# A change to a kernel

A Trainium2 kernel in raw Bass. Each change is traced through the code before it is run; then its result is given, and at the end why.

## The inputs

From the reference program:

~~~python
kernel_name = 'mk_adaln_ffn_d1_seqx_r4_737d5c'
~~~

The reference program's inputs, by name, type and shape:

~~~text
x: float32 [8, 256, 512]
cond_2048: float32 [8, 512]
L0_cond_W_emb: float32 [512, 1024]
L0_cond_b_emb: float32 [1024]
L0_cond_g_norm: float32 [512]
L0_cond_W_qkv: float32 [512, 1536]
L0_cond_g_q: float32 [32]
L0_cond_g_k: float32 [32]
L0_cond_W_out: float32 [512, 512]
L0_ffn_down_w: float32 [512, 256]
L0_ffn_down_b: float32 [256]
L0_ffn_up_w: float32 [256, 512]
L0_ffn_up_b: float32 [512]
L0_ffn_router_w: float32 [512, 8]
L0_ffn_router_b: float32 [8]
L0_ffn_shared_w1: float32 [256, 256]
L0_ffn_shared_b1: float32 [256]
L0_ffn_shared_w2: float32 [256, 256]
L0_ffn_shared_b2: float32 [256]
L0_ffn_core_w: float32 [512, 512]
L0_ffn_core_b: float32 [512]
L0_ffn_e0_w1: float32 [256, 256]
L0_ffn_e0_b1: float32 [256]
L0_ffn_e0_w2: float32 [256, 256]
L0_ffn_e0_b2: float32 [256]
L0_ffn_e1_w1: float32 [256, 512]
L0_ffn_e1_b1: float32 [512]
L0_ffn_e1_w2: float32 [512, 256]
L0_ffn_e1_b2: float32 [256]
L0_ffn_e2_w1: float32 [256, 768]
L0_ffn_e2_b1: float32 [768]
L0_ffn_e2_w2: float32 [768, 256]
L0_ffn_e2_b2: float32 [256]
L0_ffn_e3_w1: float32 [256, 1024]
L0_ffn_e3_b1: float32 [1024]
L0_ffn_e3_w2: float32 [1024, 256]
L0_ffn_e3_b2: float32 [256]
L0_ffn_e4_w1: float32 [256, 256]
L0_ffn_e4_b1: float32 [256]
L0_ffn_e4_w2: float32 [256, 256]
L0_ffn_e4_b2: float32 [256]
L0_ffn_e5_w1: float32 [256, 512]
L0_ffn_e5_b1: float32 [512]
L0_ffn_e5_w2: float32 [512, 256]
L0_ffn_e5_b2: float32 [256]
L0_ffn_e6_w1: float32 [256, 768]
L0_ffn_e6_b1: float32 [768]
L0_ffn_e6_w2: float32 [768, 256]
L0_ffn_e6_b2: float32 [256]
L0_ffn_e7_w1: float32 [256, 1024]
L0_ffn_e7_b1: float32 [1024]
L0_ffn_e7_w2: float32 [1024, 256]
L0_ffn_e7_b2: float32 [256]
~~~

## The kernel

This version passes the check below. Parts that the changes do not touch are left out, as marked.

~~~python
from contextlib import ExitStack
import concourse.bass as bass
from concourse import mybir
ALU = mybir.AluOpType
ACT = mybir.ActivationFunctionType
AX = mybir.AxisListType
F32 = mybir.dt.float32
F32R = mybir.dt.float32r
BF16 = mybir.dt.bfloat16
I32 = mybir.dt.int32
U32 = mybir.dt.uint32
P = 128
HID = [256, 512, 768, 1024, 256, 512, 768, 1024]
HEADS = 16
# ... lines 15 to 19 left out
        self.sem, self.count = sem, 0
    def inc(self, ins, by=1):
# ... lines 22 to 24 left out
def adaln_moe_program(nc, a, out):
    x, cond = a["x"], a["cond"]
    NB, SEQ, D = x.shape
    L = a["up_w"].shape[0]
    E = len(HID)
    NT = NB * SEQ // P
    TB = SEQ // P
    KC = D // P
    LC = L // P
    DH = D // HEADS
    HG = 4
    LAG = 6
    NG = HEADS // HG
# ... lines 38 to 41 left out
    NEB = B0[E]
# ... lines 43 to 51 left out
    QW = 3 * DH
    assert SEQ == 256 and D == 512 and L == 256 and DH == 32 and TB == 2
    xt_dram = x.rearrange("b (t p) d -> p (b t) d", p=P)
# ... lines 55 to 58 left out
    NHALF = 2 * (NEB + 2)
    split_dram = nc.dram_tensor("split_scratch", [P, NHALF, 2, UNIT], F32).ap()
    with ExitStack() as top:
        def sbt(name, shape, dt=F32, ctx=top):
            return ctx.enter_context(nc.sbuf_tensor(name, shape, dt))
        def sem(name):
            return top.enter_context(nc.semaphore(name))
        bank = {n: top.enter_context(nc.psum_tensor("ps_" + n, [P, 512], F32))
                for n in ("mm", "t0", "t1", "s0", "s1", "a0", "a1", "pv")}
        b_t, b_s, b_a = (bank["t0"], bank["t1"]), (bank["s0"], bank["s1"]), (bank["a0"], bank["a1"])
        b_mm, b_pv = bank["mm"], bank["pv"]
        resid = sbt("resid", [P, NT, D])
        ident = sbt("ident", [P, P])
# ... lines 72 to 82 left out
        before = sbt("before", [P, P], BF16)
# ... lines 84 to 88 left out
        EARLY = 6
        SHARED_SLOT = EARLY - 1
        early = sbt("early", [P, EARLY * 4 * LC * BLK], F32R)
        ring_early = early[:].rearrange("p (r w s n) -> p r w s n", r=EARLY, w=2, s=2)
        d_misc, d_ws, d_early, d_we = sem("d_misc"), sem("d_ws"), sem("d_early"), [sem(f"d_we{e}") for e in range(E)]
# ... lines 94 to 97 left out
        def load_gh(eng, buf, q):
            for s in range(2):
                eng.dma_start(buf[:, s, :].rearrange("p (b n) -> p b n", b=QB).bitcast(F32),
                              ght_dram[:, q * QB:(q + 1) * QB, s, :]).then_inc(d_gh[q % 2], 16)
        ght_early = xt_or_ght[:].rearrange("p (s n) -> p s n", s=2)
        def load_slot(eng, ring_slot, k, done):
            eng.dma_start(ring_slot.rearrange("p w s n -> p (w s n)").bitcast(F32),
                          split_dram[:, 2 * k + 2:2 * k + 4, :, :].rearrange("p w s n -> p (w s n)")).then_inc(done, 16)
# ... lines 106 to 117 left out
            def step(ins):
                dve.wait_ge(v_step.sem, v_step.inc(ins))
# ... lines 120 to 137 left out
        with ExitStack() as ph:
            def sb(name, shape, dt=F32):
                return sbt(name, shape, dt, ph)
# ... lines 141 to 143 left out
            assert 2 * KC * 3 * D == EARLY * 4 * LC * BLK
            w_out = pair("w_out", [P, KC, D])
            w_core = pair("w_core", [P, KC, D])
            LE = L + E
# ... lines 148 to 157 stand in the diff
            v_tok = v_rows[:, :, 0:HEADS * VW].rearrange("p t (h w) -> p t h w", w=VW)
            o_tok = xs[:].rearrange("p (t d) -> p t d", d=D)
            top8 = sb("top8", [P, TB, 8])
            idx8 = sb("idx8", [P, TB, 8], U32)
# ... lines 162 to 168 stand in the diff
            rs_b = sb("rs_b", [P, 4 * HEADS])
# ... lines 170 to 173 left out
            condT = sb("condT", [P, KC, NB])
# ... lines 175 to 178 left out
            gqk = sb("gqk", [P, DH])
            gk_b = sb("gk_b", [P, DH])
            down_bias = sb("down_bias", [P, L])
            router_bias = sb("router_bias", [P, E])
# ... lines 183 to 221 stand in the diff
            e_yT, a_yhi, v_ylo, a_gy, a_gyhi, v_gylo = (
                sem("e_yT"), sem("a_yhi"), sem("v_ylo"), sem("a_gy"), sem("a_gyhi"), sem("v_gylo"))
            e_down, v_h, a_gh, v_logits = sem("e_down"), sem("v_h"), sem("a_gh"), sem("v_logits")
# ... lines 225 to 231 stand in the diff
            halves += [up_rows[:, c, :] for c in range(LC)]
            assert len(halves) == NHALF
            HALF_STEPS = [()] + [(1, 4, 7, 10, 13, 16, 19)] + [(1, 3, 6, 8, 11, 13, 16, 19)] * 2 + [(1, 4, 7, 10, 13, 16, 19)] * (NB - 5) + [()]
            half_at = {}
# ... lines 236 to 251 left out
            NPART = len(parts)
            down_bank = b_a[0], b_pv
            def chunk_bank(b, n):
                return (b_mm, b_pv, b_t[0], b_a[0], b_s[0], b_s[1])[n] if b == 0 else b_mm
            def stage_of(n):
                return stage[n]
            W_QKV_PARTS, W_OUT_PARTS, W_CORE_PARTS, W_DOWN_PARTS = KC, KC + 1, KC + 2, KC + 3
# ... lines 259 to 265 stand in the diff
                    sp.dma_start(emb_stage[c], a["w_emb"].rearrange("(c p) n -> p c n", p=P)[:, c, :]).then_inc(d_wemb[c], 16)
# ... lines 267 to 274 left out
                def load_part(n):
                    src, _, size = parts[n]
                    if n >= KC:
                        sp.wait_ge(v_wsplit.sem, (1, 3, 4)[n - KC])
                    dst = stage_of(n)[:, 0:size]
                    if len(src.shape) == 3:
# ... lines 281 to 287 stand in the diff
                    load_emb(c)
# ... lines 289 to 300 left out
                def load_half(u):
                    if u >= 2:
                        sp.wait_ge(v_half, u - 1)
                    sp.dma_start(half_src[:, u % 2, :], halves[u]).then_inc(d_half[u % 2], 16)
# ... lines 305 to 314 stand in the diff
                load_half(1)
                sp.dma_start(b1_col[:], a["e_b1"]).then_inc(d_misc, 16)
                sp.dma_start(sb1_col[:], a["s_b1"]).then_inc(d_misc, 16)
                sp.wait_ge(p_const, P_ZEROS)
# ... lines 319 to 340 stand in the diff
            @block.gpsimd
            def _(pool):
                pc.inc(pool.memset(ident[:], 0.0))
                pool.wait_ge(p_const, 1)
# ... lines 345 to 348 left out
                pool.wait_ge(p_const, 4)
                pc.inc(pool.affine_select(out=before[:], in_=ones[:], compare_op=ALU.is_gt, fill=0.0,
                                          base=0, pattern=[[1, P]], channel_multiplier=-1))
                pc.inc(pool.iota(iota_e[:], pattern=[[1, E + 1]], base=0, channel_multiplier=0,
# ... lines 353 to 359 stand in the diff
                    pool.tensor_tensor(resid[:, i, :], resid[:, i, :], bias_out[:, 0, :], ALU.add).then_inc(p_bias, 1)
                def between(b, n):
                    if n == 0 and b == 0:
                        pool.wait_ge(d_bias, 32)
                        pool.tensor_tensor(bias_out[:, 0, :], bias_out[:, 0, :], bias_out[:, 1, :], ALU.add).then_inc(p_bias, 1)
                        pool.wait_ge(p_bias, 1)
# ... lines 366 to 368 left out
                        bias(b * TB + n)
# ... lines 370 to 389 stand in the diff
                    if b >= 2:
# ... lines 391 to 393 left out
                scatter(pool, NB - 2)
# ... lines 395 to 401 stand in the diff
                            act.wait_ge(a_ssx, i - 1)
                        act.activation(junk[:, i % 2, :], resid[:, i, :], ACT.Square,
                                       accum_out=ssx[:, i:i + 1]).then_inc(a_ssx, 1)
# ... lines 405 to 411 stand in the diff
                    for c in range(KC):
                        src = (b_t[1], b_a[1])[c // 2][:, (c % 2) * SEQ:(c % 2 + 1) * SEQ]
# ... lines 414 to 417 left out
                        act.activation(xs[:, c * SEQ:(c + 1) * SEQ], src, ACT.Identity,
                                       bias=aff_shift[:, c, b:b + 1], scale=aff_scale[:, c, b:b + 1]).then_inc(a_xaff, 1)
# ... lines 420 to 433 stand in the diff
                def squares(n):
                    if n >= 2:
# ... lines 436 to 448 stand in the diff
                    a_table.inc(act.activation(table_in[:], ident[0:1, 0:1], func))
                def exp(b, h):
                    act.wait_ge(e_ST, HEADS * b + h + 1)
                    act.activation(att[:, h % 4, :], b_a[h % 2][:], ACT.Exp).then_inc(a_exp, 1)
                def half_hi(u):
                    act.wait_ge(d_half[u % 2], 16 * (u // 2 + 1))
                    if stored_before_half(u):
# ... lines 456 to 465 stand in the diff
                row_squares(1)
                row_squares(2)
                split_hi(W_QKV_PARTS)
                act.wait_ge(v_wsplit.sem, W_QKV_PARTS)
# ... lines 470 to 472 left out
                act.wait_ge(p_const, P_VONES)
# ... lines 474 to 486 stand in the diff
                            select_heads(b)
# ... lines 488 to 493 left out
                        if b == 0 and s == LAG:
# ... lines 495 to 509 stand in the diff
                        act.wait_ge(e_yT, 2 * b + i + 1)
                        act.activation(yT[0][:, i, :], b_s[i][:], ACT.Copy).then_inc(a_yhi, 1)
                    for i in range(2):
                        act.wait_ge(v_ylo, 2 * b + i + 1)
                        act.activation(gy_f[:, i, :], b_s[i][:], ACT.Gelu).then_inc(a_gy, 1)
                    for i in range(2):
                        act.wait_ge(a_gy, 2 * b + i + 1)
# ... lines 517 to 522 stand in the diff
                    if b + 2 < NB:
# ... lines 524 to 527 left out
                    if stored_before_ght(b):
                        act.wait_ge(d_split, 16 * stored_before_ght(b))
                    else:
                        act.wait_ge(a_ssx, NT)
                    act.activation(half_split[:, 0, :], b_a[0][:], ACT.Copy).then_inc(a_ghT, 1)
            @block.vector
            def _(dve):
                def step(ins):
                    dve.wait_ge(v_step.sem, v_step.inc(ins))
# ... lines 537 to 564 left out
                def scale_x(b):
                    for t in range(TB):
                        i = b * TB + t
                        dve.tensor_scalar(xs[:, t * D:(t + 1) * D], resid[:, i, :], rx[:, i:i + 1], None,
                                          ALU.mult).then_inc(v_xs, 1)
                def split_x(b):
                    dve.wait_ge(a_xaff, KC * (b + 1))
# ... lines 572 to 574 left out
                    dve.tensor_tensor(lo, xs[:], hi.bitcast(F32), ALU.subtract).then_inc(v_xT, 1)
                def sum_squares(b, n):
                    if b == 0:
                        dve.wait_ge(a_sq, n + 1)
                    else:
                        dve.wait_ge(p_sq, 4 * (b - 1) + n + 1)
                    dve.tensor_reduce(ss[:, n, :], sq[:, n % 2, :].rearrange("p (h d) -> p h d", d=DH),
                                      AX.X, ALU.add).then_inc(v_ss, 1)
                def head_norms(b):
                    dve.wait_ge(v_ss, 4 * (b + 1))
                    if b == 0:
                        dve.wait_ge(a_mm, 4)
                    flat = lambda t: t[:].rearrange("p n h -> p (n h)")
                    rsqrt(flat(rs), rs_b[:], flat(ss), DH)
# ... lines 589 to 601 stand in the diff
                    for t in range(TB):
# ... lines 603 to 621 left out
                def norm(b, g):
                    dve.wait_ge(e_PV, NG * b + g + 1)
                    pv = b_pv[:].rearrange("p (t n) -> p t n", t=TB)[:, :, 0:HG * VW].rearrange("p t (j w) -> p t j w", w=VW)
                    dve.reciprocal(rden[:], pv[:, :, :, DH]).then_inc(v_rden, 1)
                    dve.wait_ge(v_rden, NG * b + g + 1)
                    for t in range(TB):
                        o = o_tok[:, t, g * HG * DH:(g + 1) * HG * DH].rearrange("p (j d) -> p j d", d=DH)
                        dve.tensor_tensor(o, pv[:, t, :, 0:DH], rden[:, t, :].unsqueeze(2).to_broadcast([P, HG, DH]),
                                          ALU.mult).then_inc(v_norm, 1)
                def half_lo(u):
                    dve.wait_ge(a_half, u + 1)
                    dve.tensor_tensor(half_split[:, 1, :], half_src[:, u % 2, :], half_split[:, 0, :].bitcast(F32),
                                      ALU.subtract).then_inc(v_half, 1)
                def row_max(b, h):
# ... lines 636 to 650 stand in the diff
                gn = gnorm_col[:].unsqueeze(2).to_broadcast([P, KC, NB])
                dve.scalar_tensor_tensor(out=aff_scale[:], in0=aff_scale[:], scalar=1.0, in1=gn,
                                         op0=ALU.add, op1=ALU.mult).then_inc(v_ada, 1)
# ... lines 654 to 657 left out
                dve.wait_ge(d_rows, 16 * ROWS)
# ... lines 659 to 665 stand in the diff
                split_lo(W_QKV_PARTS)
                for n in range(4):
# ... lines 668 to 680 stand in the diff
                            g = s // HG - 1
                            dve.wait_ge(e_mT, NG * b + g + 1)
                            for i in range(g % 2 * HG, (g % 2 + 1) * HG, 2):
                                dve.tensor_scalar(stacks[QW:QW + HG, i:i + 2, 0:SEQ],
                                                  b_t[1][0:HG, 0:SEQ].unsqueeze(1).to_broadcast([HG, 2, SEQ]),
                                                  -1.0, None, ALU.mult).then_inc(v_mrow, 1)
# ... lines 687 to 708 left out
                        if s >= HG and s % HG == 0 and s <= HEADS and b + 1 < NB:
                            sum_squares(b + 1, s // HG - 1)
                        if (b, s - 1) in half_at:
                            half_lo(half_at[b, s - 1])
# ... lines 713 to 731 stand in the diff
                            dve.wait_ge(d_slots, 64 * b)
                        else:
                            dve.wait_ge(d_yzero, 32)
                        dve.tensor_tensor(gh_tok[:, t, :], down_bank[t][:, 0:L], down_bias[:], ALU.add).then_inc(v_h, 1)
                    for t in range(TB):
                        dve.tensor_tensor(logits[:, b * TB + t, :], down_bank[t][:, L:LE], router_bias[:], ALU.add).then_inc(v_logits, 1)
# ... lines 738 to 741 left out
                    dve.wait_ge(p_bias, 1 + TB * (b + 1))
                    for t in range(TB):
                        dve.wait_ge(e_core, TB * b + t + 1)
                        dve.tensor_tensor(resid[:, b * TB + t, :], resid[:, b * TB + t, :], b_s[t][:], ALU.add).then_inc(v_core, 1)
                        if t == 0:
                            dve.wait_ge(a_ghT, b + 1)
                            dve.tensor_tensor(half_split[:, 1, :], b_a[0][:], half_split[:, 0, :].bitcast(F32),
                                              ALU.subtract).then_inc(v_ghT, 1)
            @block.tensor
            def _(pe):
# ... lines 752 to 767 left out
                CHUNKS = [(0, 0), (0, 1), (1, 0), (1, 1), (0, 2), (1, 2)]
                def qkv(b, n, c):
                    t, part = CHUNKS[n]
                    if c == 0:
                        if n == 0:
                            pe.wait_ge(v_xT, 2 * (b + 1))
                        if b >= 1:
                            pe.wait_ge(a_mm, 6 * b + n)
                    if b == 0 and n == 0:
                        pe.wait_ge(v_wsplit.sem, c + 1)
                    mm = three(chunk_bank(b, n)[:], [w[:, c, t * P:(t + 1) * P] for w in xt],
# ... lines 779 to 822 stand in the diff
                def scores_T(b, h):
                    g, j = h // HG, h % HG
                    if h == 0:
                        pe.wait_ge(a_sel, b + 1)
                    if j % 2 == 0:
                        pe.wait_ge(v_mrow, 2 * (NG * b + g) + j // 2 + 1)
                    if h >= 2:
                        pe.wait_ge(a_exp, HEADS * b + h - 1)
                    else:
                        if b >= 1:
                            pe.wait_ge(v_ghT, b)
                        pe.wait_ge(a_xaff, KC * min(b + 2, NB))
                    st = stacks[0:QW + HG, h % 8, :]
# ... lines 836 to 838 left out
                    mm.then_inc(e_ST, 1)
                def values(b, h):
                    g, j = h // HG, h % HG
                    pe.wait_ge(a_exp, HEADS * b + h + 1)
                    if j == 0:
                        if g >= 1:
                            pe.wait_ge(v_norm, 2 * (NG * b + g))
                        else:
                            pe.wait_ge(a_mm, 6 * b + 6)
# ... lines 848 to 850 left out
                    for t in range(TB):
                        for k in range(TB):
                            o = t * L + j * VW
                            mm = pe.matmul(b_pv[:, o:o + PVW], att[:, h % 4, k * SEQ + t * P:k * SEQ + (t + 1) * P],
                                           v_rows[:, k, h * VW:h * VW + PVW], start=k == 0, stop=k == TB - 1)
# ... lines 856 to 862 stand in the diff
                        if half == 1 and b + 1 < NB:
                            qkv(b + 1, 4, 0)
                        for c in (2 * half, 2 * half + 1):
# ... lines 866 to 871 left out
                def y_T(b):
                    pe.wait_ge(v_oT, 2 * (b + 1))
                    if b == 0:
                        pe.wait_ge(v_wsplit.sem, W_OUT_PARTS)
# ... lines 876 to 882 left out
                def down(b):
                    pe.wait_ge(a_yhi, 2 * (b + 1))
                    pe.wait_ge(v_ylo, 2 * (b + 1))
                    if b == 0:
                        pe.wait_ge(v_wsplit.sem, W_DOWN_PARTS)
                    pe.wait_ge(a_exp, HEADS * (b + 1))
                    for t in range(TB):
# ... lines 890 to 894 left out
                        mm.then_inc(e_down, 1)
# ... lines 896 to 903 left out
                def gh_T(b):
                    pe.wait_ge(a_gh, TB * (b + 1))
                    pe.wait_ge(v_logits, TB * (b + 1))
                    for c in range(LC):
                        for t in range(TB):
                            mm = pe.transpose(b_a[0][:, c * SEQ + t * P:c * SEQ + (t + 1) * P], gh_tok[:, t, c * P:(c + 1) * P], ident[:])
                    mm.then_inc(e_ghT, 1)
                pe.wait_ge(d_cond, 16)
# ... lines 912 to 919 stand in the diff
                    pe.wait_ge(d_wemb[c], 16)
                    for half, to in enumerate((b_t[0], b_a[0])):
                        mm = pe.matmul(to[0:NB, :], condT[:, c, :], emb_stage[c][:, half * D:(half + 1) * D],
                                       start=c == 0, stop=c == KC - 1)
                    mm.then_inc(e_ada, 1)
                pe.wait_ge(a_adarow, 1)
# ... lines 926 to 932 stand in the diff
                for n in range(4, 6):
# ... lines 934 to 945 stand in the diff
                            scores_T(b, s - LAG)
                        if 1 <= s <= HEADS:
                            scores(b, s - 1)
                        if s > LAG:
# ... lines 950 to 955 left out
                    if b + 1 < NB:
                        for c in range(1, KC):
                            qkv(b + 1, 4, c)
                    y_T(b)
# ... lines 960 to 965 stand in the diff
# ... lines 966 to 968 left out
        with ExitStack() as ph:
            def sb(name, shape, dt=F32):
                return sbt(name, shape, dt, ph)
# ... lines 972 to 1055 left out
            def _(sp):
# ... lines 1057 to 1066 left out
                for e in range(E):
                    first_tiles(sp, first, e + 1)
                    if e == E - 3:
                        sp.dma_start(corr_rhs[E:2 * E, :], a["e_b2"]).then_inc(d_corr, 16)
                        sp.dma_start(corr_rhs[2 * E:KX, :], a["s_b2"].unsqueeze(0)).then_inc(d_corr, 16)
# ... lines 1072 to 1083 left out
                for i in range(NT):
                    sp.wait_ge(v_up, i + 1)
                    sp.dma_start(out_dram[:, i, :], resid[:, i, :]).then_inc(d_out, 16)
# ... lines 1087 to 1094 left out
                    def step(ins):
                        pool.wait_ge(p_by_row.sem, p_by_row.inc(ins))
# ... lines 1097 to 1197 left out
                def step(ins):
                    dve.wait_ge(vk.sem, vk.inc(ins))
# ... lines 1200 to 1472 left out
~~~

## The check

Each version is built for the chip and then run in the instruction-level simulator with its race detector on. The run must end, and the outputs must be finite and agree with the reference within bounds. A version can fail by a data race, a semaphore race, a deadlock, NaN or inf, wrong values, a read of memory that it has not written, or a refusal by the build. The simulator fills memory that was never written with NaN and refuses most reads of bytes that still belong to an earlier tile.

## Change 1, to the kernel above

~~~diff
--- before.py
+++ after.py
@@ -148,10 +148,10 @@
             w_down = pair("w_down_router", [P, KC, LE])
             xs = sb("xs", [P, KC * SEQ])
             xt = [xt_or_ght[:, i * KC * SEQ:(i + 1) * KC * SEQ].rearrange("p (c s) -> p c s", c=KC) for i in range(2)]
-            qkraw = sb("qkraw", [P, 4, D])
+            qkraw = sb("qkraw", [P, 2, 4, D])
             sq = sb("sq", [P, 2, D])
-            q_tok = sb("q_tok", [P, TB, HEADS, QW], F32R)
-            k_tok = sb("k_tok", [P, TB, HEADS, QW], F32R)
+            group_T = sb("group_T", [P, 2, 4 * SEQ], F32R)
+            passage = sb("passage", [P, 4, 512], F32R)
             stacks = sb("stacks", [P, 8, 512], F32R)
             att = sb("att", [P, 4, 512])
             v_rows = sb("v_rows", [P, TB, HEADS * VW + PVW - VW])
@@ -162,7 +162,6 @@
             idxf = sb("idxf", [P, TB, 8])
             rowmax = sb("rowmax", [P, 2, TB, HG])
             table_in = sb("table_in", [1, 1])
-            ident_r = sb("ident_r", [P, P], F32R)
             rden = sb("rden", [P, TB, HG])
             ss = sb("ss", [P, 4, HEADS])
             rs = sb("rs", [P, 4, HEADS])
@@ -183,39 +182,36 @@
             half_src = sb("half_src", [P, 2, UNIT])
             half_split = sb("half_split", [P, 2, UNIT], F32R)
             bias_out = sb("bias_out", [P, 2, D])
-            oT = stacks[:, 0:2, :], stacks[:, 2:4, :]
+            oT = passage[:, 0:2, :], passage[:, 2:4, :]
             yT = stacks[:, 4:6, :], stacks[:, 6:8, :]
             gyT = oT
             gy_f = att[:, 0:2, :]
             stage = tuple(t.rearrange("p a b -> p (a b)") for t in (
-                att[:], qkraw[:], resid[:, NT - 6:NT - 3, :], resid[:, NT - 3:NT, :],
+                att[:], qkraw[:, 1], resid[:, NT - 6:NT - 3, :], resid[:, NT - 3:NT, :],
                 att[:], resid[:, NT - 8:NT - 4, :], resid[:, NT - 4:NT - 1, :]))
             ada_row = sq[0:NB].rearrange("p a b -> p (a b)")
             junk = half_split
             emb_stage = (sq[:].rearrange("p a b -> p (a b)"), v_rows[:].rearrange("p t w -> p (t w)")[:, 0:2 * D],
                          half_src[:].rearrange("p a b -> p (a b)"), bias_out[:].rearrange("p a b -> p (a b)"))
-            def quarter(n, part):
-                w = (q_tok, k_tok)[n % 2][:, n // 2, :, :].rearrange("p h (r d) -> p h r d", d=DH)
-                if n % 2 == 0:
-                    return w[:, :, 1:2, :] if part else w[:, :, 0:3:2, :]
-                return w[:, :, 2:3, :] if part else w[:, :, 0:2, :]
-            def times(n, r):
-                return qkraw[:, n, :].rearrange("p (h d) -> p h d", d=DH).unsqueeze(2).to_broadcast([P, HEADS, r, DH])
-            d_x = [sem(f"d_x{b}") for b in range(NB)]
+            def by_feature(g, part):
+                return group_T[:, g % 2, :].rearrange("p (a l n) -> p a l n", a=2, l=2)[:, :, part, :]
+            def stack_of(h):
+                return stacks[0:QW, h % 8, :]
+            d_x = [sem(f"d_x{b}") for b in range(4)]
             d_cond, d_small, d_wemb = sem("d_cond"), sem("d_small"), [sem(f"d_wemb{c}") for c in range(KC)]
             d_rows, d_w = sem("d_rows"), [sem(f"d_w{n}") for n in range(KC)]
             p_const = sem("p_const")
             pc = Sem(p_const)
             v_wsplit, a_wsplit = Sem(sem("v_wsplit")), Sem(sem("a_wsplit"))
             a_ssx, a_table = sem("a_ssx"), Sem(sem("a_table"))
-            e_condT, e_ada, e_adaT = sem("e_condT"), sem("e_ada"), sem("e_adaT")
-            v_condT, v_ada, a_adarow, v_adarow = sem("v_condT"), sem("v_ada"), sem("a_adarow"), sem("v_adarow")
+            e_ada = sem("e_ada")
+            v_ada, a_adarow, v_adarow = sem("v_ada"), sem("a_adarow"), sem("v_adarow")
             a_sq = sem("a_sq")
             v_xs, e_xT, a_xaff, v_xT = sem("v_xs"), sem("e_xT"), sem("a_xaff"), sem("v_xT")
             e_qkv, a_mm = sem("e_qkv"), sem("a_mm")
             p_sq, p_gq, v_ss = sem("p_sq"), sem("p_gq"), sem("v_ss")
-            v_qn, a_qhi, v_qlo = sem("v_qn"), sem("a_qhi"), sem("v_qlo")
-            e_T, a_evT, v_evT = sem("e_T"), sem("a_evT"), sem("v_evT")
+            v_qn, e_T, a_Thi, v_Tlo = sem("v_qn"), sem("e_T"), sem("a_Thi"), sem("v_Tlo")
+            d_stack = [sem(f"d_stack{i}") for i in range(8)]
             e_S, v_max, e_mT, v_mrow, a_sel = sem("e_S"), sem("v_max"), sem("e_mT"), sem("v_mrow"), sem("a_sel")
             e_ST, a_exp, e_PV, v_rden, v_norm = sem("e_ST"), sem("a_exp"), sem("e_PV"), sem("v_rden"), sem("v_norm")
             e_oT, a_of, v_oT = sem("e_oT"), sem("a_of"), sem("v_oT")
@@ -225,7 +221,7 @@
             d_yzero = sem("d_yzero")
             e_core, v_core, e_ghT, a_ghT, v_ghT = sem("e_core"), sem("v_core"), sem("e_ghT"), sem("a_ghT"), sem("v_ghT")
             d_half, a_half, v_half, d_split = [sem("d_half0"), sem("d_half1")], sem("a_half"), sem("v_half"), sem("d_split")
-            d_bias, p_bias, p_eye = sem("d_bias"), sem("p_bias"), sem("p_eye")
+            d_bias, p_bias = sem("d_bias"), sem("p_bias")
             halves = [a["s_w"].rearrange("p (h n) -> p h n", n=UNIT)[:, w, :] for w in range(2)]
             halves += [a["e_w"][:, k, w, :] for k in range(NEB) for w in range(2)]
             up_rows = a["up_w"].rearrange("(c p) n -> p c n", p=P)
@@ -259,7 +255,9 @@
             block = ph.enter_context(nc.Block())
             SMALL = 2
             ROWS = 4
-            P_IDENT, P_ZEROS, P_CONSTS, P_VONES = 2, 3, 7, 9
+            P_IDENT, P_ZEROS, P_CONSTS, P_VONES, P_EYE = 2, 3, 7, 9, 9 + KC
+            E_CONDT, E_ADA, E_ADAT = 1, 1 + KC, 2 + KC
+            V_CONDT, V_AFFINE, V_GAINS = 1, 2, 3
             @block.sync
             def _(sp):
                 def load_emb(c):
@@ -281,7 +279,7 @@
                         dst = dst.rearrange("p (c n) -> p c n", c=KC)
                     sp.dma_start(dst, src).then_inc(d_w[n % KC], 16)
                 def load_x(b):
-                    sp.dma_start(resid[:, b * TB:(b + 1) * TB, :], xt_dram[:, b * TB:(b + 1) * TB, :]).then_inc(d_x[b], 16)
+                    sp.dma_start(resid[:, b * TB:(b + 1) * TB, :], xt_dram[:, b * TB:(b + 1) * TB, :]).then_inc(d_x[b % 4], 16)
                 sp.dma_start(cond_row[:], cond).then_inc(d_cond, 16)
                 load_x(0)
                 for c in range(KC):
@@ -305,10 +303,23 @@
                 def store_half(u):
                     sp.wait_ge(v_half, u + 1)
                     sp.dma_start(split_dram[:, u, :, :], half_split[:].bitcast(F32)).then_inc(d_split, 16)
+                def build_stack(b, h):
+                    g, j = h // HG, h % HG
+                    sp.wait_ge(v_Tlo, NG * b + g + 1)
+                    if h >= 8:
+                        sp.wait_ge(e_ST, HEADS * b + h - 8 + 1)
+                    elif b >= 1:
+                        sp.wait_ge(e_ST, HEADS * b)
+                        if h >= HG:
+                            sp.wait_ge(e_down, TB * b)
+                    pieces = group_T[j * DH:(j + 1) * DH, g % 2, :].rearrange("p (a n) -> p a n", a=4).bitcast(F32)
+                    for r, src in enumerate((pieces[:, 0:4:2, :], pieces[:, 1:3, :], pieces[:, 0:4:3, :])):
+                        sp.dma_start(stacks[r * DH:(r + 1) * DH, h % 8, :].rearrange("p (a n) -> p a n", a=2).bitcast(F32),
+                                     src).then_inc(d_stack[h % 8], 16)
                 def store_ght(b):
                     sp.wait_ge(v_ghT, b + 1)
                     sp.dma_start(ght_dram[:, b, :, :], half_split[:].bitcast(F32)).then_inc(d_split, 16)
-                sp.wait_ge(e_ada, KC)
+                sp.wait_ge(e_ada, E_ADA)
                 sp.dma_start(bias_out[:, 0, :], a["up_b"].partition_broadcast(P)).then_inc(d_bias, 16)
                 sp.dma_start(bias_out[:, 1, :], a["core_b"].partition_broadcast(P)).then_inc(d_bias, 16)
                 load_half(0)
@@ -319,22 +330,34 @@
                 sp.dma_start(y_dram.rearrange("(n p) d -> p n d", p=P),
                              gh_tok[:, 0, :].unsqueeze(1).to_broadcast([P, (MAXT + 1) * ST // P, L])).then_inc(d_yzero, 16)
                 sp.dma_start(slots_dram.rearrange("(e r) d -> e r d", r=REGION)[:, 0, :], gh_tok[0:E, 0, :]).then_inc(d_yzero, 16)
+                for h in range(HG):
+                    build_stack(0, h)
                 for b in range(NB):
-                    if b == NB - 1:
-                        sp.wait_ge(e_qkv, 6 * NB)
-                        sp.wait_ge(d_split, 16 * (NHALF + NB - 1))
-                        load_gh(sp, ght_early, 0)
-                        load_slot(sp, ring_early[:, SHARED_SLOT], -1, d_ws)
-                        for k in range(EARLY - 1):
-                            load_slot(sp, ring_early[:, k], k, d_early)
-                    for s in HALF_STEPS[b]:
-                        store_half(half_at[b, s])
-                        if half_at[b, s] + 2 < NHALF:
-                            load_half(half_at[b, s] + 2)
-                    if b == 0:
-                        sp.wait_ge(v_wsplit.sem, NPART)
-                        for later in range(4, NB):
-                            load_x(later)
+                    for s in range(HEADS + LAG):
+                        if s == 1:
+                            for h in range(HG, 2 * HG):
+                                build_stack(b, h)
+                        if 2 * HG <= s + 2 < HEADS:
+                            build_stack(b, s + 2)
+                        if (b, s - 2) in half_at:
+                            u = half_at[b, s - 2]
+                            store_half(u)
+                            if u + 2 < NHALF:
+                                load_half(u + 2)
+                        if b == 0 and s == HEADS:
+                            sp.wait_ge(v_wsplit.sem, NPART)
+                            for later in range(4, NB):
+                                load_x(later)
+                        if b == NB - 1 and s == HEADS - 2:
+                            sp.wait_ge(e_qkv, 6 * NB)
+                            sp.wait_ge(d_split, 16 * (NHALF + NB - 1))
+                            load_gh(sp, ght_early, 0)
+                            load_slot(sp, ring_early[:, SHARED_SLOT], -1, d_ws)
+                            for k in range(EARLY - 1):
+                                load_slot(sp, ring_early[:, k], k, d_early)
+                    if b + 1 < NB:
+                        for h in range(HG):
+                            build_stack(b + 1, h)
                     store_ght(b)
                 sp.wait_ge(d_split, 16 * (NHALF + NB))
                 sp.wait_ge(d_yzero, 32)
@@ -353,7 +376,7 @@
                                  allow_small_or_imprecise_dtypes=True))
                 pc.inc(pool.memset(chosen_sum[:, 0, :], 0.0))
                 assert pc.count == P_CONSTS
-                pool.wait_ge(e_ada, KC)
+                pool.wait_ge(e_ada, E_ADA)
                 pc.inc(pool.memset(v_rows[:, :, HEADS * VW:], 0.0))
                 pc.inc(pool.memset(v_tok[:, :, :, DH:VW], 1.0))
                 def bias(i):
@@ -370,20 +393,20 @@
                 pool.wait_ge(d_w[W_QKV_PARTS % KC], 16 * (W_QKV_PARTS // KC + 1))
                 for c in range(KC):
                     diagonal = stage_of(W_QKV_PARTS)[:, c * D + c * P:c * D + (c + 1) * P]
-                    pool.tensor_tensor(diagonal, diagonal, ident[:], ALU.add).then_inc(p_eye, 1)
+                    pool.tensor_tensor(diagonal, diagonal, ident[:], ALU.add).then_inc(p_const, 1)
                 g_b = gqk[:].unsqueeze(1).to_broadcast([P, HEADS, DH])
                 for b in range(NB):
                     for n in range(4):
                         pool.wait_ge(a_mm, 6 * b + n + 1)
                         if b >= 1:
                             pool.wait_ge(v_ss, 4 * b + n - 1)
-                            pool.tensor_tensor(sq[:, n % 2, :], qkraw[:, n, :], qkraw[:, n, :], ALU.mult).then_inc(p_sq, 1)
+                            pool.tensor_tensor(sq[:, n % 2, :], qkraw[:, b % 2, n, :], qkraw[:, b % 2, n, :], ALU.mult).then_inc(p_sq, 1)
                         if n % 2 == 0:
                             if b == 0:
-                                pool.wait_ge(v_ada, 2)
+                                pool.wait_ge(v_ada, V_GAINS)
                             else:
                                 pool.wait_ge(p_sq, 4 * (b - 1) + n + 1)
-                            q = qkraw[:, n, :].rearrange("p (h d) -> p h d", d=DH)
+                            q = qkraw[:, b % 2, n, :].rearrange("p (h d) -> p h d", d=DH)
                             pool.tensor_tensor(q, q, g_b, ALU.mult).then_inc(p_gq, 1)
                         if b >= 1:
                             between(b - 1, n)
@@ -395,7 +418,7 @@
             @block.scalar
             def _(act):
                 def row_squares(b):
-                    act.wait_ge(d_x[b], 16)
+                    act.wait_ge(d_x[b % 4], 16 * (b // 4 + 1))
                     for t in range(TB):
                         i = b * TB + t
                         if i >= 2:
@@ -405,7 +428,7 @@
                 def split_hi(n):
                     act.wait_ge(d_w[n % KC], 16 * (n // KC + 1))
                     if n == W_QKV_PARTS:
-                        act.wait_ge(p_eye, KC)
+                        act.wait_ge(p_const, P_EYE)
                     _, (hi, _), size = parts[n]
                     a_wsplit.inc(act.activation(hi, stage_of(n)[:, 0:size], ACT.Copy))
                 def x_affine(b):
@@ -420,14 +443,15 @@
                 def select_heads(b):
                     if b >= 1:
                         act.wait_ge(e_core, TB * b)
-                    act.activation(stacks[QW:QW + HG, :, SEQ:2 * SEQ].rearrange("p (r j) n -> p r j n", j=HG),
-                                   ident[QW:QW + HG, QW:QW + HG].unsqueeze(1).unsqueeze(3).to_broadcast([HG, 2, HG, SEQ]),
+                    r0 = 1 if b >= 1 else 0
+                    act.activation(stacks[QW:QW + HG, r0 * HG:2 * HG, SEQ:2 * SEQ].rearrange("p (r j) n -> p r j n", j=HG),
+                                   ident[QW:QW + HG, QW:QW + HG].unsqueeze(1).unsqueeze(3).to_broadcast([HG, 2 - r0, HG, SEQ]),
                                    ACT.Copy).then_inc(a_sel, 1)
                 def copy_chunk(b, n):
                     act.wait_ge(e_qkv, 6 * b + n + 1)
                     src = chunk_bank(b, n)
                     if n < 4:
-                        act.activation(qkraw[:, n, :], src[:], ACT.Copy).then_inc(a_mm, 1)
+                        act.activation(qkraw[:, b % 2, n, :], src[:], ACT.Copy).then_inc(a_mm, 1)
                     else:
                         act.activation(v_tok[:, n - 4, :, 0:DH], src[:].rearrange("p (h d) -> p h d", d=DH),
                                        ACT.Copy).then_inc(a_mm, 1)
@@ -436,13 +460,11 @@
                         act.wait_ge(v_ss, n - 1)
                     act.wait_ge(e_qkv, n + 1)
                     act.activation(sq[:, n % 2, :], chunk_bank(0, n)[:], ACT.Square).then_inc(a_sq, 1)
-                def q_hi(b, ns):
-                    for n in ns:
-                        act.wait_ge(v_qn, 4 * b + n + 1)
-                        act.activation(quarter(n, 0), times(n, 2), ACT.Copy).then_inc(a_qhi, 1)
-                def ev_T(b, h):
-                    act.wait_ge(e_T, HEADS * b + h + 1)
-                    act.activation(stacks[0:QW, h % 8, :], b_t[h % 2][0:QW, :], ACT.Copy).then_inc(a_evT, 1)
+                def T_hi(b, g):
+                    act.wait_ge(e_T, NG * b + g + 1)
+                    if b >= 1 or g >= 2:
+                        act.wait_ge(e_S, HEADS * b + HG * (g - 1))
+                    act.activation(by_feature(g, 0), b_t[0][:].rearrange("p (a n) -> p a n", a=2), ACT.Copy).then_inc(a_Thi, 1)
                 def load_table(func):
                     if a_table.count:
                         act.wait_ge(a_table.sem, a_table.count)
@@ -456,10 +478,10 @@
                         act.wait_ge(d_split, 16 * stored_before_half(u))
                     act.activation(half_split[:, 0, :], half_src[:, u % 2, :], ACT.Copy).then_inc(a_half, 1)
                 row_squares(0)
-                act.wait_ge(e_ada, KC)
+                act.wait_ge(e_ada, E_ADA)
                 act.activation(ada_row[:, 0:D], b_t[0][0:NB, :], ACT.Copy).then_inc(a_adarow, 1)
                 split_hi(0)
-                act.wait_ge(v_ada, 1)
+                act.wait_ge(v_ada, V_AFFINE)
                 x_affine(0)
                 for n in range(1, W_QKV_PARTS):
                     split_hi(n)
@@ -474,13 +496,11 @@
                 copy_chunk(0, 4)
                 split_hi(W_OUT_PARTS)
                 copy_chunk(0, 5)
-                q_hi(0, range(4))
+                T_hi(0, 0)
                 x_affine(1)
                 load_table(ACT.Exp)
                 for b in range(NB):
                     for s in range(HEADS + LAG):
-                        if s < HEADS and s % 2 == 0:
-                            ev_T(b, s)
                         if s < HEADS and s % HG == HG - 1 and b + 1 < NB:
                             copy_chunk(b + 1, s // HG)
                         if s == 1:
@@ -495,15 +515,14 @@
                             act.wait_ge(v_wsplit.sem, W_OUT_PARTS)
                         if s >= LAG:
                             exp(b, s - LAG)
+                        if s % HG == 0 and s // HG + 1 < NG:
+                            T_hi(b, s // HG + 1)
                         if (b, s) in half_at:
                             half_hi(half_at[b, s])
-                        if s == HEADS + LAG - 1 and b + 1 < NB:
-                            q_hi(b + 1, (0,))
                     for i in range(2):
                         act.wait_ge(e_oT, 2 * b + i + 1)
                         act.activation(oT[0][:, i, :], b_t[i][:], ACT.Copy).then_inc(a_of, 1)
                     if b + 1 < NB:
-                        q_hi(b + 1, (1, 2, 3))
                         copy_chunk(b + 1, 4)
                     load_table(ACT.Gelu)
                     for i in range(2):
@@ -517,6 +536,7 @@
                         act.activation(gyT[0][:, i, :], gy_f[:, i, :], ACT.Copy).then_inc(a_gyhi, 1)
                     if b + 1 < NB:
                         copy_chunk(b + 1, 5)
+                        T_hi(b + 1, 0)
                     for t in range(TB):
                         act.wait_ge(v_h, 2 * b + t + 1)
                         act.activation(gh_tok[:, t, :], gh_tok[:, t, :], ACT.Gelu).then_inc(a_gh, 1)
@@ -589,13 +609,13 @@
                     dve.wait_ge(p_gq, 2 * (b + 1))
                 def normalise(b, ns):
                     for n in ns:
-                        q = qkraw[:, n, :].rearrange("p (h d) -> p h d", d=DH)
+                        q = qkraw[:, b % 2, n, :].rearrange("p (h d) -> p h d", d=DH)
                         dve.tensor_tensor(q, q, rs[:, n, :].unsqueeze(2).to_broadcast([P, HEADS, DH]),
                                           ALU.mult).then_inc(v_qn, 1)
-                def q_lo(b, ns):
-                    for n in ns:
-                        dve.wait_ge(a_qhi, 4 * b + n + 1)
-                        dve.tensor_tensor(quarter(n, 1), times(n, 1), quarter(n, 0)[:, :, 0:1, :].bitcast(F32), ALU.subtract).then_inc(v_qlo, 1)
+                def T_lo(b, g):
+                    dve.wait_ge(a_Thi, NG * b + g + 1)
+                    dve.tensor_tensor(by_feature(g, 1), b_t[0][:].rearrange("p (a n) -> p a n", a=2),
+                                      by_feature(g, 0).bitcast(F32), ALU.subtract).then_inc(v_Tlo, 1)
                 def choose(b):
                     tiles = slice(b * TB, (b + 1) * TB)
                     dve.wait_ge(v_logits, TB * (b + 1))
@@ -636,15 +656,15 @@
                     dve.wait_ge(e_S, HEADS * b + h + 1)
                     dve.tensor_reduce(rowmax[:, (h // HG) % 2, :, h % HG], b_s[h % 2][:].rearrange("p (t k) -> p t k", t=TB),
                                       AX.X, ALU.max).then_inc(v_max, 1)
-                dve.wait_ge(e_condT, 1)
-                dve.tensor_copy(condT[:], b_s[0][:, 0:KC * NB].rearrange("p (c b) -> p c b", b=NB)).then_inc(v_condT, 1)
+                dve.wait_ge(e_ada, E_CONDT)
+                dve.tensor_copy(condT[:], b_s[0][:, 0:KC * NB].rearrange("p (c b) -> p c b", b=NB)).then_inc(v_ada, 1)
                 dve.wait_ge(a_ssx, TB)
                 rsqrt(rx[:, 0:TB], rs_b[:, 0:TB], ssx[:, 0:TB], D)
                 scale_x(0)
-                dve.wait_ge(e_ada, KC)
+                dve.wait_ge(e_ada, E_ADA)
                 dve.tensor_copy(ada_row[:, D:2 * D], b_a[0][0:NB, :]).then_inc(v_adarow, 1)
                 dve.wait_ge(d_small, 16 * SMALL)
-                dve.wait_ge(e_adaT, 1)
+                dve.wait_ge(e_ada, E_ADAT)
                 ada = b_s[1][:, 0:64].rearrange("p (f b) -> p f b", b=NB)
                 step(dve.tensor_tensor(aff_shift[:], ada[:, KC:, :], bemb_col[:, KC:].unsqueeze(2).to_broadcast([P, KC, NB]), ALU.add))
                 step(dve.tensor_tensor(aff_scale[:], ada[:, 0:KC, :], bemb_col[:, 0:KC].unsqueeze(2).to_broadcast([P, KC, NB]), ALU.add))
@@ -659,7 +679,6 @@
                 dve.scalar_tensor_tensor(out=gqk[:], in0=gqk[:], scalar=float(DH) ** -0.5, in1=gk_b[:],
                                          op0=ALU.mult, op1=ALU.mult).then_inc(v_ada, 1)
                 dve.wait_ge(p_const, P_CONSTS)
-                step(dve.tensor_copy(ident_r[:], ident[:]))
                 dve.wait_ge(a_ssx, 2 * TB)
                 rsqrt(rx[:, TB:2 * TB], rs_b[:, 0:TB], ssx[:, TB:2 * TB], D)
                 scale_x(1)
@@ -668,13 +687,12 @@
                     sum_squares(0, n)
                 head_norms(0)
                 normalise(0, range(4))
-                q_lo(0, range(4))
+                T_lo(0, 0)
                 split_x(1)
                 for b in range(NB):
                     for s in range(HEADS + LAG + 1):
-                        if s < HEADS and s % 2 == 1:
-                            dve.wait_ge(e_T, HEADS * b + s + 1)
-                            dve.tensor_copy(stacks[0:QW, s % 8, :], b_t[1][0:QW, :]).then_inc(v_evT, 1)
+                        if s % HG == 1 and s // HG + 1 < NG:
+                            T_lo(b, s // HG + 1)
                         if 1 <= s <= HEADS:
                             row_max(b, s - 1)
                         if s > HG and s % HG == 1 and s // HG <= NG:
@@ -713,19 +731,20 @@
                     for i in range(2):
                         dve.wait_ge(a_of, 2 * b + i + 1)
                         dve.tensor_tensor(oT[1][:, i, :], b_t[i][:], oT[0][:, i, :].bitcast(F32), ALU.subtract).then_inc(v_oT, 1)
+                    if b + 1 < NB:
+                        normalise(b + 1, (2, 3))
                     if b >= 1:
                         place(dve, b - 1, b_pv)
                     if b + 2 < NB:
                         scale_x(b + 2)
-                    if b + 1 < NB:
-                        normalise(b + 1, (2, 3))
-                        q_lo(b + 1, range(4))
                     for i in range(2):
                         dve.wait_ge(a_yhi, 2 * b + i + 1)
                         dve.tensor_tensor(yT[1][:, i, :], b_s[i][:], yT[0][:, i, :].bitcast(F32), ALU.subtract).then_inc(v_ylo, 1)
                     for i in range(2):
                         dve.wait_ge(a_gyhi, 2 * b + i + 1)
                         dve.tensor_tensor(gyT[1][:, i, :], gy_f[:, i, :], gyT[0][:, i, :].bitcast(F32), ALU.subtract).then_inc(v_gylo, 1)
+                    if b + 1 < NB:
+                        T_lo(b + 1, 0)
                     for t in range(TB):
                         dve.wait_ge(e_down, TB * b + t + 1)
                         if b >= 1:
@@ -779,44 +798,37 @@
                                [w[:, c, part * D:(part + 1) * D] for w in w_qkv], c == 0, c == KC - 1)
                     if c == KC - 1:
                         mm.then_inc(e_qkv, 1)
-                def stack_T(b, h):
-                    if h == 0:
-                        pe.wait_ge(v_qlo, 4 * (b + 1))
+                def qk_T(b, g):
+                    if g == 0:
+                        pe.wait_ge(v_qn, 4 * (b + 1))
                         if b >= 1:
                             pe.wait_ge(v_oT, 2 * b - 1)
-                    if h == 1:
-                        pe.wait_ge(a_xaff, KC * min(b + 2, NB))
-                    if h >= 2:
-                        if h % 2 == 0:
-                            pe.wait_ge(a_evT, 8 * b + h // 2)
-                        else:
-                            pe.wait_ge(v_evT, 8 * b + h // 2)
-                    if h >= 7 and h % HG == HG - 1:
-                        pe.wait_ge(v_mrow, 2 * (NG * b + h // HG))
-                    for half, src in ((0, q_tok), (1, k_tok)):
+                    else:
+                        pe.wait_ge(v_Tlo, NG * b + g)
+                    for half in range(2):
                         for t in range(TB):
                             o = (half * TB + t) * P
-                            mm = pe.transpose(b_t[h % 2][0:QW, o:o + P].bitcast(F32R), src[:, t, h, :], ident_r[:])
+                            mm = pe.transpose(b_t[0][:, o:o + P], qkraw[:, b % 2, 2 * t + half, g * P:(g + 1) * P], ident[:])
                     mm.then_inc(e_T, 1)
                 def scores(b, h):
-                    if h % 2 == 0:
-                        pe.wait_ge(a_evT, 8 * b + h // 2 + 1)
-                    else:
-                        pe.wait_ge(v_evT, 8 * b + h // 2 + 1)
+                    pe.wait_ge(d_stack[h % 8], 48 * (2 * b + h // 8 + 1))
                     if h >= 2:
                         pe.wait_ge(v_max, HEADS * b + h - 1)
                     elif b >= 1:
                         pe.wait_ge(v_core, TB * b)
                     else:
                         pe.wait_ge(a_mm, 5 + h)
-                    st = stacks[0:QW, h % 8, :]
+                    st = stack_of(h)
                     for t in range(TB):
                         mm = pe.matmul(b_s[h % 2][:, t * SEQ:(t + 1) * SEQ], st[:, t * P:(t + 1) * P], st[:, SEQ:2 * SEQ],
                                        start=True, stop=True)
                     mm.then_inc(e_S, 1)
                 def max_T(b, g):
                     pe.wait_ge(v_max, HEADS * b + HG * (g + 1))
-                    pe.wait_ge(v_evT, 8 * b + min(2 * g + 3, HEADS // 2))
+                    if g == 0:
+                        pe.wait_ge(a_xaff, KC * min(b + 2, NB))
+                    else:
+                        pe.wait_ge(v_mrow, 2 * (NG * b + g))
                     for t in range(TB):
                         mm = pe.transpose(b_t[1][0:HG, t * P:(t + 1) * P], rowmax[:, g % 2, t, :], ident[:])
                     mm.then_inc(e_mT, 1)
@@ -856,7 +868,7 @@
                     if j == HG - 1:
                         mm.then_inc(e_PV, 1)
                 def o_T(b):
-                    pe.wait_ge(a_evT, 8 * (b + 1))
+                    pe.wait_ge(v_Tlo, NG * (b + 1))
                     pe.wait_ge(v_mrow, 2 * NG * (b + 1))
                     for half in range(2):
                         pe.wait_ge(v_norm, NG * (2 * b + half + 1))
@@ -912,8 +924,8 @@
                 pe.wait_ge(p_const, P_IDENT)
                 for c in range(KC):
                     mm = pe.transpose(b_s[0][:, c * NB:(c + 1) * NB], cond_row[:, c * P:(c + 1) * P], ident[0:NB, 0:NB])
-                mm.then_inc(e_condT, 1)
-                pe.wait_ge(v_condT, 1)
+                mm.then_inc(e_ada, 1)
+                pe.wait_ge(v_ada, V_CONDT)
                 for c in range(KC):
                     if c == KC - 1:
                         x_T(0)
@@ -926,7 +938,7 @@
                 pe.wait_ge(v_adarow, 1)
                 for f in range(2 * KC):
                     mm = pe.transpose(b_s[1][:, f * NB:(f + 1) * NB], ada_row[:, f * P:(f + 1) * P], ident[0:NB, 0:NB])
-                mm.then_inc(e_adaT, 1)
+                mm.then_inc(e_ada, 1)
                 for c in range(KC):
                     for n in range(4):
                         qkv(0, n, c)
@@ -934,12 +946,13 @@
                     for c in range(KC):
                         qkv(0, n, c)
                 x_T(1)
+                qk_T(0, 0)
                 for b in range(NB):
                     for s in range(HEADS + LAG + 1):
-                        if s < HEADS:
-                            stack_T(b, s)
-                            if b + 1 < NB:
-                                qkv(b + 1, s // HG, s % HG)
+                        if s % HG == 0 and s // HG + 1 < NG:
+                            qk_T(b, s // HG + 1)
+                        if s < HEADS and b + 1 < NB:
+                            qkv(b + 1, s // HG, s % HG)
                         if s == HEADS + 1:
                             max_T(b, NG - 1)
                         if LAG <= s < HEADS + LAG:
@@ -960,6 +973,7 @@
                     if b + 1 < NB:
                         for c in range(KC):
                             qkv(b + 1, 5, c)
+                        qk_T(b + 1, 0)
                     if b + 2 < NB:
                         x_T(b + 2)
                     down(b)
~~~

### Trace

1. Hunks in order:
 - Buffers: `qkraw` gains a parity dim. `q_tok`, `k_tok` and `ident_r` go; `group_T` and `passage` arrive.
 - Aliases: `oT` and `gyT` move to `passage`, stage 1 to `qkraw[:, 1]`. `quarter` and `times` give way to `by_feature` and `stack_of`.
 - Semaphores: `d_x` shrinks to 4. `e_condT`/`e_adaT` fold into `e_ada`, `v_condT` into `v_ada`, `p_eye` into `p_const`. `a_Thi`, `v_Tlo` and eight `d_stack` are new.
 - SP: `build_stack` copies `group_T` to `stacks` by DMA; the loop is now per step.
 - Pool: new thresholds and `qkraw` indices.
 - ACT: `T_hi` replaces `q_hi`/`ev_T`; `select_heads` writes only slots 4 to 7 when b >= 1.
 - DVE: `T_lo` replaces `q_lo` and the odd evacuations; `normalise(b+1,(2,3))` moves earlier.
 - PE: `qk_T` replaces `stack_T`; waits change in `scores`, `max_T` and `o_T`.

2. Space per partition: `qkraw` +8192, `group_T` +8192, `passage` +8192, token buffers -24576, `ident_r` -512. The net is -512 bytes. Semaphores: ten added; eight named ones and NB-4 of `d_x` removed.

3. Values. CHUNKS makes n = 2t+part, and `qk_T` reads `2 * t + half`, columns g*128 onward, so q lands at `b_t[0]` columns 0:256 and k at 256:512. `group_T` pieces are q-hi, q-lo, k-hi, k-lo. The slices 0:4:2, 1:3, 0:4:3 give (qh,kh), (ql,kh), (qh,kl). The old quarters held q as hi,lo,hi and k as hi,hi,lo. These are identical rows. Head 4g+j sits at partitions 32j to 32j+31.

4. Operands. The transposes are fp32 into one whole bank, with a 128x128 `ident`. Each DMA has partitions in dim 0, 32 of them, then dims of 2 and 256; later dims do not step partitions. F32R destinations are bitcast to F32 as in `load_slot`. The `[HG, 2 - r0, HG, SEQ]` broadcast matches its slice for r0=1. All are legal.

5. Merged counters. `e_ada`: condT gives 1, the KC=4 matmuls give 2 to 5, the ada transposes give 6; E_ADA=5 and E_ADAT=6 agree. `v_ada`: condT 1, `aff_scale` 2, `gqk` 3; x_affine waits 2, Pool waits 3. `p_const`: 9 from `pc`, then four diagonals, 13 = P_EYE. Each has a single producing engine.

6. Can `d_stack` be met by a mixture? Each head adds 48, and slot h%8 is used twice per batch. `scores` waits 48*(2b + h//8 + 1): h=0,b=0 wants 48; h=8 wants 96; h=15,b=7 wants 768. The build of h=8 waits `e_ST` >= 16b+1, which PE issues after `scores(b,0)` consumed the earlier count. The next batch waits `e_ST` >= 16b. No two rounds are in flight together.

7. Is `group_T` overwritten while a DMA still reads it? `T_hi(b,g)` waits `e_S` >= 16b+4(g-1). For g=2 that is 16b+4, the scores of heads 0 to 3, each of which waited its full 48. For g=0, b=1 it is 12, covering group 2 of batch 0, the former holder of half 0. For g=1, b=1 it is 16, covering group 3. `T_lo` follows `a_Thi`, and the build waits `v_Tlo`, so both writers precede each read.

8. `stacks` rows 0 to 95: h>=8 waits the `e_ST` of h-8; batch starts wait 16b; slots 4 to 7, also `yT`, wait `e_down` >= 2b, after `down` has read them. `a_yhi` writes follow `e_yT`, which PE reaches after all `scores_T`. Rows 96 to 99: slots 0 to 3 keep the selector half because `oT` no longer lies there and mrow writes only columns 0:SEQ. Slots 4 to 7 are rewritten after `e_core`. `e_mT` from in-order PE follows the group's old `scores_T`.

9. PSUM `b_t[0]`: `qk_T(b,g)` waits `v_Tlo` >= 4b+g, so the DVE read (behind ACT's) is over. At g=0, b>=1 it waits `v_oT` >= 2b-1, the first half of the last oT. At b=0 `v_qn` >= 4 follows `v_ss`, hence the ACT squares of chunk 2. `o_T` waits `v_Tlo` >= 4(b+1). `b_t[1]`: `max_T` waits `a_xaff` for g=0, else `v_mrow` >= 2(4b+g), the previous group's two reads.

10. `qkraw` parity. `copy_chunk(b+1,n)` waits an `e_qkv` that PE issued after every `qk_T(b-1,...)`, which read the same half. Stage 1 in `qkraw[:, 1]` is first overwritten at ACT s=3 of batch 0, after `act.wait_ge(v_wsplit.sem, W_QKV_PARTS)`.

11. Deadlock through SP's in-order queue? Startup: `qk_T(0,0)`, `T_hi`, `T_lo`, builds 0 to 3; none needs a later SP command of the printed part. At s=1 builds 4 to 7 need `T_lo(b,1)` at DVE s=1, from `T_hi` at ACT s=0. At s=6 build 8 needs `T_lo(b,2)` (DVE s=5) and `e_ST` 16b+1 (PE s=6). PE by then has needed only heads up to 4. At s=10 build 12 needs `T_lo(b,3)` (DVE s=9), behind `T_hi` at ACT s=8, behind `scores(b,7)` at PE s=8, built at s=1. Build 15 at s=13 needs `e_ST` 16b+8, PE s=13, while PE wants head 15 only at s=16.

12. Halves: a half of step s is made at ACT s, DVE s+1, stored at SP s+2. ACT's half at 6 needs the store of the half at 4, which stands behind build 8, needing PE s=6; ACT's exp(0) needed that already. The half at 13 needs the store at SP 13, behind build 15: PE s=13 wants `a_exp` 6, ACT s=11. The last one, 19, is stored at s=21 < 22. Last batch: HALF_STEPS is empty, so `d_split` can fill by s=14.

13. Batch tail: PE runs y_T, chunk 5, `qk_T(b+1,0)`, x_T, down. `qk_T` wants `v_qn` 4(b+2), given before `place`. ACT reaches `T_hi` after chunk 5; DVE reaches `T_lo` after v_gylo, ahead of waiting for `e_down`. No cycle.

14. `d_x[b % 4]`: batches 3 and 7 share one semaphore. If ACT's wait of 16 for batch 3 were not before `load_x(7)`, increments could mix. Also the later loads now stand behind build 15, so an ACT wait for batch 4 early in batch 0 would hang. `act.wait_ge(a_ssx, NT)` shows all squares end by the end of batch 0, but the lines that call `row_squares(3)` and onward are left out. This stays unsettled.

15. Weighing: the riskiest new access is the SBUF-to-SBUF DMA reading `group_T` against the next `T_hi`. It is closed by `act.wait_ge(e_S, HEADS * b + HG * (g - 1))` with `pe.wait_ge(d_stack[h % 8], ...)`. The residual risks are a semaphore race or a hang around `d_x`, neither shown by a printed line. The forecast is a pass.

Verdict before the run: it passes the check (chance of passing: 71 in 100).

### Result

The version passed the check.

## Why change 1 passed

A near version failed with a semaphore race:

~~~text
SemaphoreRace: PE (I-3926) waits for semaphore $160 d_stack0 >= 48, which can be met by SP (I-91) (incremented it to 16), SP (I-92) (incremented it to 32), SP (I-93) (incremented it to 48) and also by SP (I-107) (incremented it to 64), SP (I-108) (incremented it to 80), SP (I-109) (incremented it to 96): on hardware the wait may pass after either.
~~~

From that version to this one:

~~~diff
--- before.py
+++ after.py
@@ -198,5 +198,5 @@
             def stack_of(h):
                 return stacks[0:QW, h % 8, :]
-            d_x = [sem(f"d_x{b}") for b in range(NB)]
+            d_x = [sem(f"d_x{b}") for b in range(4)]
             d_cond, d_small, d_wemb = sem("d_cond"), sem("d_small"), [sem(f"d_wemb{c}") for c in range(KC)]
             d_rows, d_w = sem("d_rows"), [sem(f"d_w{n}") for n in range(KC)]
@@ -212,5 +212,5 @@
             p_sq, p_gq, v_ss = sem("p_sq"), sem("p_gq"), sem("v_ss")
             v_qn, e_T, a_Thi, v_Tlo = sem("v_qn"), sem("e_T"), sem("a_Thi"), sem("v_Tlo")
-            d_stack = [sem(f"d_stack{i}") for i in range(4)]*2
+            d_stack = [sem(f"d_stack{i}") for i in range(8)]
             e_S, v_max, e_mT, v_mrow, a_sel = sem("e_S"), sem("v_max"), sem("e_mT"), sem("v_mrow"), sem("a_sel")
             e_ST, a_exp, e_PV, v_rden, v_norm = sem("e_ST"), sem("a_exp"), sem("e_PV"), sem("v_rden"), sem("v_norm")
@@ -280,5 +280,5 @@
                     sp.dma_start(dst, src).then_inc(d_w[n % KC], 16)
                 def load_x(b):
-                    sp.dma_start(resid[:, b * TB:(b + 1) * TB, :], xt_dram[:, b * TB:(b + 1) * TB, :]).then_inc(d_x[b], 16)
+                    sp.dma_start(resid[:, b * TB:(b + 1) * TB, :], xt_dram[:, b * TB:(b + 1) * TB, :]).then_inc(d_x[b % 4], 16)
                 sp.dma_start(cond_row[:], cond).then_inc(d_cond, 16)
                 load_x(0)
@@ -419,5 +419,5 @@
             def _(act):
                 def row_squares(b):
-                    act.wait_ge(d_x[b], 16)
+                    act.wait_ge(d_x[b % 4], 16 * (b // 4 + 1))
                     for t in range(TB):
                         i = b * TB + t
~~~

The place most easily broken is the new hand-over through `stacks`. SP issues three DMAs per head, and PE waits `pe.wait_ge(d_stack[h % 8], 48 * (2 * b + h // 8 + 1))`. By a skill page, DMAs in flight on one semaphore can fill each other's count, so slots that can be filled at the same time need separate semaphores where a wait counts only some of them, and each slot needs a closed round: the next increments ordered after the wait or after the increments it counted.

`d_stack = [sem(f"d_stack{i}") for i in range(8)]` gives the first. For heads 8 to 15, `sp.wait_ge(e_ST, HEADS * b + h - 8 + 1)` gives the second; for the first eight of a later batch, `sp.wait_ge(e_ST, HEADS * b)` does. PE issues that `scores_T` after the `scores` wait on the slot's previous round.

The near version had `range(4)]*2`, so heads 0 and 4 shared `d_stack0`. Head 4 of batch 0 reuses no slot, so its build waits only for `v_Tlo` >= 2. SP I-107 to I-109, likely head 4, could therefore add to the count before head 0's three pieces had landed and before PE I-3926 had passed 48. With the wait formula unchanged, head 4's own wait would also be 48, already met by head 0's pieces.

The other differing lines change `d_x`, which the message does not name.

On a chip. No chip run of this version is shown, and a pass in the simulator leaves that open.

The trace in hindsight. The forecast was right. Step 6 decided it: its 48 per head, its two rounds per batch and the `e_ST` orders all recount correctly, up to 768 for h=15, b=7.

Step 12 is false at "ACT's half at 6 needs the store of the half at 4, which stands behind build 8". In the lists that hold 6, the preceding half is at 3, and its store at SP s=5 comes before build 8. It is the half at 7, in the other list, that needs the store of the half at 4; that store stands at SP s=6 behind build 8. The argument that no cycle forms still holds.

Step 14 rested on left-out `row_squares` calls. The pass settles, for the simulator, that `d_x[b % 4]` neither races nor hangs.

To carry over. When a change hands ring slots over by several DMAs that add to one semaphore, check that slots which can be filled at the same time have separate semaphores where a wait counts only some of them, and that the next round's increments are ordered after the consumer's wait on the previous round, or after the increments that wait counted.
